# A change to a kernel

A Trainium2 kernel in Tile. Each change is traced through the code before it is run; then its result is given, and at the end why.

## The inputs

From the reference program:

~~~python
kernel_name = 'mk_conv_preact_d2_conv_nhwc64_2f6f09'
~~~

The reference program's inputs, by name, type and shape:

~~~text
x: float32 [1, 512, 512, 64]
L0_conv_sequence_mask: int32 [1, 512]
L0_conv_norm_w: float32 [64]
L0_conv_norm_b: float32 [64]
L0_conv_left_w: float32 [64, 64]
L0_conv_left_b: float32 [64]
L0_conv_right_w: float32 [64, 64]
L0_conv_right_b: float32 [64]
L0_conv_lgate_w: float32 [64, 64]
L0_conv_lgate_b: float32 [64]
L0_conv_rgate_w: float32 [64, 64]
L0_conv_rgate_b: float32 [64]
L0_conv_ogate_w: float32 [64, 64]
L0_conv_ogate_b: float32 [64]
L0_conv_onorm_w: float32 [64]
L0_conv_onorm_b: float32 [64]
L0_conv_out_w: float32 [64, 64]
L0_conv_out_b: float32 [64]
L1_conv_w_real: float32 [64, 64, 12, 12]
L1_conv_w_imag: float32 [64, 64, 12, 12]
~~~

## The kernel

This version passes the check below. Parts that the changes do not touch are left out, as marked.

~~~python
from contextlib import ExitStack
import numpy as np
import concourse.bass as bass
import concourse.tile as tile
from concourse import mybir
from concourse._compat import with_exitstack
F32 = mybir.dt.float32
I32 = mybir.dt.int32
AF = mybir.ActivationFunctionType
ALU = mybir.AluOpType
AX = mybir.AxisListType
PSUM = bass.MemoryType.PSUM
DRAM = bass.MemoryType.DRAM
P = 128
N = 512
C = 64
S = 4
# ... lines 18 to 20 left out
U = RB // 2
# ... lines 22 to 24 left out
EPS = 1e-5
JC = 32
NJ = N // JC
K = 2 * P
AHEAD = 15
# ... lines 30 to 32 left out
def conv_preact_kernel(ctx: ExitStack, tc: tile.TileContext, t: dict):
    nc = tc.nc
    x, out = t["x"], t["out"]
    const = ctx.enter_context(tc.tile_pool(name="const", bufs=1))
    dram = ctx.enter_context(tc.tile_pool(name="dram", bufs=1, space=DRAM))
# ... lines 38 to 53 left out
    with tc.tile_pool(name="ix", bufs=1) as xp, tc.tile_pool(
        name="ixp", bufs=1, space=PSUM
    ) as xps, tc.manual_schedule():
# ... lines 57 to 90 left out
        def mark(sb):
            for b in range(4):
                one = slice(sb * P, (sb + 1) * P)
# ... lines 94 to 114 left out
    def load_weights(pool, queue):
# ... lines 116 to 127 left out
        ):
            raw = pool.tile([P, P], F32, name="raw_" + name)
            b = pool.tile([P, 1], F32, name="v_" + name)
            if not split:
                nc.vector.memset(raw, 0.0)
            for r in range(2):
                for k in range(2):
                    if split or r == k:
                        queue.dma_start(raw[r * C : (r + 1) * C, k * C : (k + 1) * C], t[parts[k] + "_w"])
                queue.dma_start(b[r * C : (r + 1) * C, :], t[parts[r] + "_b"].rearrange("(c o) -> c o", o=1))
            loaded.append((name, *norms[norm], raw, b, C if split else P))
        def steps(keep, room):
            made = {}
            def begin(name, nw, nb, raw, b, k):
                scaled = pool.tile([P, P], F32, name="scaled_" + name, tag="scaled")
                nc.vector.tensor_scalar(scaled, raw, nw, None, ALU.mult)
                ps = made[name] = room()
                nc.tensor.matmul(ps[:, :P], center, scaled, start=True, stop=True)
                nc.tensor.matmul(ps[:, P : P + 1], raw[:k], nb[:k], start=True, stop=True)
            def end(name, nw, nb, raw, b, k):
                ps = made.pop(name)
# ... lines 149 to 195 left out
    def group_norm_affine(keep, sets, each, name, with_mean=lambda: None, with_variance=lambda ab: None, rooms=None):
# ... lines 197 to 199 left out
        with tc.tile_pool(name="gn_" + name, bufs=1) as gp, ExitStack() as own:
            if rooms is None:
                gps = own.enter_context(tc.tile_pool(name="gnp_" + name, bufs=1, space=PSUM))
# ... lines 203 to 227 left out
            rs = rsqrt(gp, var_ps, 1.0 / n, EPS, [P, groups])
            if groups == G:
                nc.vector.tensor_mul(mine[:, 0, :], rs, pick)
                nc.vector.tensor_reduce(ab[:, 0:1], mine[:, 0, :], AX.X, ALU.add)
            else:
                nc.vector.tensor_copy(ab[:, 0:1], rs)
            nc.vector.tensor_mul(ab[:, 1:2], ab[:, 2:3], ab[:, 0:1])
        return ab
    def spectral(ab2, mode):
        with tc.tile_pool(name="sw", bufs=1) as sw, tc.tile_pool(name="sps", bufs=1, space=PSUM) as sps, tc.tile_pool(
            name="spq", bufs=2, space=PSUM
        ) as spq:
# ... lines 240 to 276 left out
            of = sw.tile([P, MODES, P], F32, name="of")
# ... lines 278 to 286 left out
            for hb in range(4):
                hs = slice(hb * P, (hb + 1) * P)
                for part in range(2):
                    for nh in range(2):
                        ns = slice(6 * nh, 6 * nh + 6)
                        ps = spq.tile([P, 6, C], F32, name="q_ps")
                        for k, basis in enumerate(((0, 1), (2, 0))[part]):
                            nc.tensor.matmul(
                                ps, hinv[:, basis, hs], oft[:, ns, k, :], start=(k == 0), stop=(k == 1)
# ... lines 296 to 298 left out
                nc.gpsimd.dma_start(inv_d[:, hs, :].rearrange("n p o -> p n o"), qt[:, hb])
    def general(gc):
# ... lines 301 to 307 left out
        with tc.tile_pool(name="wprep", bufs=1) as wp, tc.tile_pool(name="wps", bufs=2, space=PSUM) as wps:
            for step in load_weights(wp, nc.scalar)[1](gc, lambda: wps.tile([P, P + 1], F32, name="made_ps")):
# ... lines 310 to 315 left out
        with tc.tile_pool(name="mprep", bufs=1) as mp:
# ... lines 317 to 335 left out
        with tc.tile_pool(name="st1", bufs=1) as sp:
            stats = sp.tile([P, G, NCH, 6], F32, name="stats1")
            with tc.tile_pool(name="st1x", bufs=3) as xp:
# ... lines 339 to 354 left out
        def layer_norm_sums(ps_pool, sq_pool, var, u, src):
            cps = ps_pool.tile([P, N], F32, name="center_ps", tag="a")
            nc.tensor.matmul(cps, center, src, start=True, stop=True)
            sq = sq_pool.tile([P, N], F32, name="sq")
            nc.scalar.activation(sq, cps, AF.Square)
            for b in range(4):
                nc.tensor.matmul(var[:, u, b, :], sq[:, b * P : (b + 1) * P], avg_h, start=True, stop=True)
        def layer_norm_rstd(pool, var):
# ... lines 363 to 366 left out
            rs = pool.tile([P, U * 4 * 2], F32, name="ln_rs")
            nc.vector.reciprocal(rs, sd)
            rb = pool.tile([P, U * 4 * 2, C], F32, name="ln_rb")
            nc.gpsimd.tensor_copy(rb, rs.unsqueeze(2).to_broadcast([P, U * 4 * 2, C]))
# ... lines 371 to 378 left out
        with tc.tile_pool(name="bx", bufs=3) as xp, tc.tile_pool(name="bg", bufs=3) as gp, tc.tile_pool(
            name="bw", bufs=3
        ) as wk, tc.tile_pool(name="bo", bufs=2) as op, tc.tile_pool(name="bpa", bufs=3, space=PSUM) as pa, tc.tile_pool(
            name="bpv", bufs=1, space=PSUM
        ) as pv, tc.tile_pool(name="bpp", bufs=4, space=PSUM) as pp:
# ... lines 384 to 394 left out
            def proj_out(q, gt, rb):
                og = op.tile([P, U * N], F32, name="o_ogate")
                res = [op.tile([P, U * N], F32, name=f"o_sides{a}") for a in range(2)]
                for u in range(U):
                    xn = wk.tile([P, N], F32, name="xn")
                    layer_norm_scale(pa, xn, unit(gt, u), unit(rb, u))
                    def project(k):
                        pair = []
                        for a in range(2):
                            h = slice(a * C, (a + 1) * C)
                            ps = pp.tile([P, N], F32, name=k + "_ps", tag="p")
                            nc.tensor.matmul(ps, weights[k][h], xn[h], start=True, stop=True)
                            pair.append(ps)
                        return pair
                    sigs = []
                    for gps in project("gates"):
                        sig = wk.tile([P, N], F32, name="sig")
                        nc.scalar.activation(sig, gps, AF.Sigmoid, bias=biases["gates"])
                        sigs.append(sig)
                    for a, sps in enumerate(project("sides")):
# ... lines 415 to 429 left out
        with tc.tile_pool(name="cin", bufs=3) as ip, tc.tile_pool(name="cout", bufs=3) as op, tc.tile_pool(
            name="cps", bufs=6, space=PSUM
        ) as pp:
            for c in range(C):
                lt = ip.tile([P, 4, 2, HALF], F32, name="lt")
                rt = ip.tile([P, 4, 2, HALF], F32, name="rt")
                for side, dst in enumerate((lt, rt)):
# ... lines 437 to 457 left out
        with tc.tile_pool(name="st2", bufs=1) as sp:
            stats = sp.tile([P, G, NB, 6], F32, name="stats2")
            with tc.tile_pool(name="dx", bufs=3) as xp, tc.tile_pool(name="dt", bufs=3) as tp, tc.tile_pool(
                name="dg", bufs=2
            ) as gp, tc.tile_pool(name="dw", bufs=3) as wk, tc.tile_pool(
                name="dpa", bufs=3, space=PSUM
            ) as pa, tc.tile_pool(name="dpv", bufs=1, space=PSUM) as pv, tc.tile_pool(
                name="dpp", bufs=3, space=PSUM
            ) as pp, tc.tile_pool(name="dpf", bufs=1, space=PSUM) as pf:
# ... lines 467 to 479 left out
                        on = wk.tile([P, N], F32, name="on")
# ... lines 481 to 510 left out
        with tc.tile_pool(name="ex", bufs=4) as xp, tc.tile_pool(name="ei", bufs=4) as ip, tc.tile_pool(
            name="eps", bufs=6, space=PSUM
# ... lines 513 to 524 left out
    def compact(fc):
# ... lines 526 to 530 left out
        tiles = x.rearrange("o h (k j) c -> (o h k) (j c)", k=NJ)
# ... lines 532 to 542 left out
        def slots_of(engine, jc, first=0, last=JC):
            regs = []
            for k in range(first, last, 16):
                _, some = nc.values_load_multi_w_load_instructions(
# ... lines 547 to 552 left out
        xc = held.enter_context(tc.tile_pool(name="xc", bufs=1)).tile([P, K + 1, 2, C], F32, name="xc")
# ... lines 554 to 566 left out
        center_x = fc.tile([P, P], F32, name="center_x")
        gate_x = fc.tile([P, P], F32, name="gate_x")
        with tc.tile_pool(name="wt", bufs=1) as cp:
            with tc.tile_pool(name="f1", bufs=1) as sp, tc.tile_pool(name="f1x", bufs=2) as xp, tc.tile_pool(
                name="f1y", bufs=4
            ) as yp, tc.tile_pool(name="f1p", bufs=6, space=PSUM) as pt, tc.manual_schedule():
                loaded, _ = load_weights(cp, nc.sync)
                mkp = ExitStack()
                mk = mkp.enter_context(tc.tile_pool(name="mk", bufs=1, space=PSUM))
                made = mk.tile([P, 4, P], F32, name="made_w")
# ... lines 577 to 579 left out
                def scale_weights(i):
                    name, nw, nb, raw, b, k = loaded[i]
                    scales[i] = cp.tile([P, P], F32, name="scaled_" + name, tag="scaled")
                    nc.scalar.mul(scales[i], raw, nw)
                def center_weights(i):
                    name, nw, nb, raw, b, k = loaded[i]
                    nc.tensor.matmul(made[:, i, :], center, scales.pop(i), start=True, stop=True)
                    nc.tensor.matmul(made_b[:, i : i + 1], raw[:k], nb[:k], start=True, stop=False)
                    nc.tensor.matmul(made_b[:, i : i + 1], ident, b, start=False, stop=True)
                def keep_weights():
                    for i, (name, nw, nb, raw, b, k) in enumerate(loaded):
                        weights[name] = raw if i < 2 else fc.tile([P, P], F32, name="w_" + name)
                        nc.scalar.copy(weights[name], made[:, i, :])
# ... lines 593 to 598 left out
                def turn_wide(i):
                    nc.tensor.matmul(made[:, i, :], scales.pop(i), ident, start=True, stop=True)
                def keep_wide():
                    for i, name in enumerate(("ogate", "out")):
                        rows_of[name] = fc.tile([P, C], F32, name="bias_row_" + name)
                        nc.scalar.copy(rows_of[name], made[:, i, :C])
                    nc.scalar.copy(mask_s, made[:, 2:4, :].rearrange("p b k -> p (b k)"))
# ... lines 606 to 609 left out
                def fetch_tile(jc):
                    xg = xp.tile([P, 2, JC, C], F32, name="xg")
                    xgs[jc] = xg, [xg[:, 0], xg[:, 1]] + [yp.tile([P, JC, C], F32, name="yg") for _ in range(2)]
                    for r, part in enumerate(xgs[jc][1]):
                        gather(part.rearrange("p j c -> p (j c)"), tiles, src_i, r, jc)
                def keep(engine, copy, jc, first, last):
                    for j, slot in enumerate(slots_of(engine, jc, first, last), first):
# ... lines 617 to 653 left out
            def load_sides(c, rows=slice(0, P)):
                for k, (name, src) in enumerate((("left", left_d), ("right", right_d))):
# ... lines 656 to 663 left out
            with tc.tile_pool(name="fn", bufs=3) as np_, tc.tile_pool(name="fw", bufs=2) as wk, tc.tile_pool(
                name="fr", bufs=3
            ) as rp, tc.tile_pool(name="fg", bufs=1) as sp, tc.tile_pool(name="fo", bufs=5) as op, tc.tile_pool(
                name="fpt", bufs=2, space=PSUM
            ) as pt, tc.tile_pool(name="fpp", bufs=1, space=PSUM) as pp, tc.tile_pool(
                name="fpc", bufs=1, space=PSUM
            ) as pc, tc.manual_schedule():
# ... lines 671 to 693 left out
                def centered(q):
                    if q % 2 == 0 or q >= lead:
                        cps = spare("cc_ps")
                    else:
                        cps = spare("rc_ps") if q < 7 else pp.tile([P, N], F32, name=four[(q - 7) // 2])
                    cps = cps.rearrange("p (i c) -> p i c", c=C)
                    for i in range(4):
                        nc.tensor.matmul(
                            cps[:, 2 * i : 2 * i + 2, :], gts(q)[:, i * P : (i + 1) * P], center, start=True, stop=True
                        )
                    sq = wk.tile([P, 8, C], F32, name="sqc")
                    nc.scalar.activation(sq, cps, AF.Square)
                    k, n = divmod(q, QB)
                    if n == 0:
                        totals[k] = rp.tile([P, QB * 8], F32, name="total")
                    return sq, totals[k].rearrange("p (r n i) -> p n i r", r=2, n=QB)[:, n]
# ... lines 710 to 712 left out
                def spread(k):
# ... lines 714 to 720 left out
                    for o in (slice(0, N), slice(N, QB * N)) if k == 0 else (slice(0, QB * N),):
                        for r in range(2):
                            h = slice(r * C, (r + 1) * C)
# ... lines 724 to 730 left out
                def project(q, k):
                    made = [pp.tile([P, N], F32, name=f"{k}_c{r}") for r in range(2)]
                    for r, ps in enumerate(made):
                        h = slice(r * C, (r + 1) * C)
                        nc.tensor.matmul(ps, weights[k][h], xns[q][h], start=True, stop=True)
                    return made
# ... lines 737 to 746 left out
                prepare += [lambda: nc.vector.tensor_scalar(center_x, center, ab1[:, 0:1], None, ALU.mult)]
                prepare += [lambda: nc.vector.tensor_scalar(gate_x, weights["ogate"], ab1[:, 0:1], None, ALU.mult)]
# ... lines 749 to 756 left out
                for q in range(-lead - 1, groups):
# ... lines 758 to 780 left out
                    if live(lead):
                        sq, total = centered(q + lead)
# ... lines 783 to 791 left out
                    if live(lead):
                        nc.vector.tensor_reduce(
                            total, sq.rearrange("p (i r) c -> p i r c", r=2), AX.X, ALU.add
# ... lines 795 to 797 left out
                    if live(0):
                        for side, dst in enumerate((left_d, right_d)):
# ... lines 800 to 803 left out
                        if q >= groups - 4:
                            load_sides(q - groups + 4, slice(0, early_rows))
        with held:
            with tc.tile_pool(name="ti", bufs=5) as ip, tc.tile_pool(name="tt", bufs=3) as tp, tc.tile_pool(
                name="to", bufs=4
            ) as op, tc.tile_pool(name="tpt", bufs=5, space=PSUM) as ps_t, tc.tile_pool(
                name="tpo", bufs=3, space=PSUM
            ) as ps_o, tc.manual_schedule():
                turned_c, sides_c = {}, {}
                def turn_sides(c):
                    for name in ("left", "right"):
                        raw = raws.pop((name, c))
                        tps = turned_c[name, c] = ps_t.tile([P, 2, K], F32, name="side_ps")
                        for kb in range(2):
                            for b in range(2):
                                nc.tensor.transpose(
                                    tps[:, kb, b * P : (b + 1) * P], raw[:, b, kb * P : (kb + 1) * P], ident
# ... lines 821 to 846 left out
                for c in range(4):
                    load_sides(c, slice(early_rows, P))
# ... lines 849 to 857 left out
            SIZE = 8
            LEAD = 13
            RING = 5
            first = K * 2 // 64
            total_g = (first + len(units)) * SIZE
            with tc.manual_schedule(), tc.tile_pool(name="late", bufs=1) as lp:
                sets = chunk_sets(lp, 8)
                col_basis = lp.tile([P, 4, M2], F32, name="col_basis")
                nc.scalar.dma_start(col_basis, t["c_table"][:, :, 2:])
                turn = lp.tile([P, P], F32, name="turn")
                nc.scalar.dma_start(turn, t["c_turn"])
                last_basis = lp.tile([P, 8, M2], F32, name="last_basis")
                nc.scalar.dma_start(last_basis, t["c_last_basis"])
                last_mask = lp.tile([P, M2], F32, name="last_mask")
                nc.scalar.dma_start(last_mask, t["c_last_mask"])
                sums = lp.tile([P, MODES, M2], F32, name="sums")
                nc.vector.memset(sums, 0.0)
                def place(i):
                    return places[:, i * 64 * C : (i + 1) * 64 * C].rearrange("p (n c) -> p n c", c=C)
                wide = places[:, 3 * 64 * C : 3 * 64 * C + C * MODES * MODES].rearrange("p (a b) -> p a b", a=C)
                parts = wide.rearrange("p a b -> p (a b)").rearrange("p (k f) -> p k f", k=2)
                modes_t = places[:, 7 * 64 * C : 7 * 64 * C + M2 * C].rearrange("p (m c) -> p m c", c=C)
                def columns(h, pool):
                    q = P if h < 3 else P - JC
                    by = modes_t.rearrange("p (m k) c -> p m (k c)", k=2)
                    ps = pool.tile([P, 4, P], F32, name="t_ps").rearrange("p i k -> p (i k)")[:, : MODES * M2]
                    ps = ps.rearrange("p (m n) -> p m n", m=MODES)
                    for m in range(MODES):
                        nc.tensor.matmul(ps[:, m, :], by[:q, m, :], col_basis[:q, h, :], start=h < 3 or m == 0, stop=h < 3)
                    if h < 3:
                        nc.vector.tensor_add(sums, sums, ps)
                    return ps
                def fetch(h):
                    q = P if h < 3 else P - JC
                    (nc.scalar if h == 3 else nc.sync).dma_start(modes_t[:q], modes_d[h * P : h * P + q])
                spread_e = places[:, 7 * 64 * C - 8 * 2 * MODES * M2 : 7 * 64 * C]
                spread_e = spread_e.rearrange("p (j k m n) -> p j k m n", j=8, k=2, m=MODES)
                def prepare(some):
                    for i in some:
                        nc.scalar.mul(spread_e[:, :, i // MODES, i % MODES, :], last_basis, last_mask[:, i : i + 1])
                free = 3 * 64 * C + C * MODES * MODES
                buffers = [place(7)[:, JC:], places[:, free : free + JC * C].rearrange("p (n c) -> p n c", c=C)]
                buffers += [place(2)[:, r * JC : (r + 1) * JC] for r in range(2)]
                ranked = [h.rearrange("s (k j) c -> (s k) (j c)", k=NJ // 2) for h in x1_h]
                tiles_left = [(jc, b) for jc in range(NJ) for b in range(4)]
                fetched = {}
                def fetch_rows(i):
                    jc, b = tiles_left[i]
                    fetched[jc, b] = buffers[i % AHEAD]
                    gather(fetched[jc, b].rearrange("p j c -> p (j c)"), ranked[jc // 8], dst_i, b, jc % 8)
                ends = []
                transposed = ExitStack()
                ps_t = transposed.enter_context(tc.tile_pool(name="np_t", bufs=2, space=PSUM))
                with tc.tile_pool(name="np_x", bufs=LEAD + 2) as tp, tc.tile_pool(name="np_q", bufs=2) as sqp, tc.tile_pool(
                    name="np_s", bufs=3
                ) as small, tc.tile_pool(name="oz", bufs=4) as zp, tc.tile_pool(
# ... lines 914 to 920 stand in the diff
                        nc.vector.tensor_copy(both[hs, :C], center[hs, hs])
                        nc.vector.tensor_copy(both[hs, C:], weights["out"][hs, hs])
                    scratch = ps_n.tile([P, 4, P], F32, name="scratch")
                    sum_ps = [scratch[:, 3, i * G : (i + 1) * G] for i in range(2)]
                    bias_ps = {"out": scratch[:, 2, :C], "ogate": scratch[:, 2, C:]}
                    for name, ps in bias_ps.items():
                        nc.vector.tensor_copy(ps, rows_of[name])
                    totals = [scratch[:, i, : SIZE * 8] for i in range(2)]
                    factors = [scratch[:, i, SIZE * 8 :] for i in range(2)]
                    eps = lp.tile([P, 1], F32, name="eps")
                    nc.vector.memset(eps, EPS)
                    xts, rss, sqs, us, zs, fs, st = {}, {}, {}, {}, {}, {}, {}
                    last = len(units) - 1
                    products_t = [place(6).rearrange("p n c -> p (n c)")[:, i * 2 * N : (i + 1) * 2 * N] for i in range(4)]
                    def x_of(k):
                        return place(order[k % RING])
                    def load_product(q):
                        for h in range(2):
                            nc.sync.dma_start(
                                products_t[q % 4][h * C : (h + 1) * C],
                                tri_d.rearrange("c j i -> c (j i)")[:, (2 * q + h) * 2 * N : (2 * q + h + 1) * 2 * N],
                            )
                    def transpose(s):
                        k, n = divmod(s, SIZE)
                        if k < first:
                            return
                        flat = x_of(k - first).rearrange("p n c -> p (n c)")
                        tps = ps_t.tile([P, 4, P], F32, name="t_ps")
                        for i in range(4):
                            o = (8 * n + 2 * i) * C
# ... lines 951 to 964 stand in the diff
                        for i in range(4):
                            for h in range(2):
                                hs = slice(h * C, (h + 1) * C)
                                nc.tensor.matmul(ps[:, h, i, :], of[hs, i, :], both[hs], start=True, stop=True)
                        xts[s] = tp.tile([P, 4, P], F32, name="xt_c")
                        return ps
                    def raw(s):
                        return xts[s].rearrange("p h (i c) -> p (h i) c", c=C).rearrange("p (h i) c -> p h i c", h=2)
                    def of_pair(t, e):
                        return t.rearrange("p (h e i) c -> p h e i c", h=2, e=2)[:, :, e]
                    def squared(s, cps):
                        n = s % SIZE
                        if n % 2 == 0:
# ... lines 978 to 984 stand in the diff
                    def summed(s):
                        k, n = divmod(s, SIZE)
                        nc.vector.tensor_reduce(
                            totals[k % 2][:, 8 * (n - 1) : 8 * (n + 1)], sqs.pop(s // 2), AX.X, ALU.add
                        )
                    def root(k):
                        rss[k] = small.tile([P, SIZE * 8], F32, name="rs_n")
                        nc.scalar.activation(rss[k], totals[k % 2], AF.Sqrt, bias=eps, scale=1.0 / C)
                    def load(k, r):
                        jc, half = units[k]
                        gather(
                            x_of(k)[:, r * JC : (r + 1) * JC].rearrange("p j c -> p (j c)"), tiles, src_i, 2 * half + r, jc
                        )
                    def load_u(jc):
                        us[jc] = place(5 + jc % 2).rearrange("p (j r) c -> p j r c", r=2)
                        for j, slot in enumerate(slots_of(mybir.EngineType.SP, jc)):
                            nc.sync.dma_start(us[jc][:, j], u_d[:, bass.ds(slot, 1)].rearrange("p o r c -> p (o r) c"))
                    def gated(k, c):
                        jc, half = units[k]
                        if half == 0:
                            u = us[jc][:, 16 * (c % 2) : 16 * (c % 2) + 16, c // 2, :]
                        else:
                            u = rows_of["out"].unsqueeze(1).to_broadcast([P, 16, C])
                        nc.gpsimd.tensor_mul(zs[k, c], zs[k, c], u)
                    def added(k, c):
                        xr = x_of(k)[:, 16 * c : 16 * c + 16, :]
# ... lines 1011 to 1017 stand in the diff
                        for i, ps in enumerate(made):
                            xr = x_of(last)[:, 48 + 8 * i : 56 + 8 * i, :]
                            nc.vector.tensor_add(xr, xr, ps)
                    def store(k, r):
                        jc, half = units[k]
                        b = 2 * half + r
                        nc.sync.dma_start(
                            x1_h[jc // 8][b * P : (b + 1) * P, (jc % 8) * JC : (jc % 8 + 1) * JC, :].rearrange("p j c -> p (j c)"),
                            x_of(k)[:, r * JC : (r + 1) * JC].rearrange("p j c -> p (j c)"),
                        )
                    def transform(k, r):
                        jc, half = units[k]
                        if k % 2 == 0 and r == 0:
                            fs[jc] = ps_f.tile([P, N], F32, name="f_ps")
                        for g in range(4):
                            o = r * JC + 8 * g
                            nc.tensor.matmul(
                                fs[jc][32 * g : 32 * g + 32, :], hb[:, 2 * half + r, :],
                                x_of(k)[:, o : o + 8, :].rearrange("p j c -> p (j c)"),
                                start=(k % 2 == 0 and r == 0), stop=(k % 2 == 1 and r == 1), tile_position=(0, 32 * g),
                            )
                    def save(jc):
                        ft = places[:, 7 * 64 * C + M2 * C : 7 * 64 * C + 32 * C].rearrange("p (j c) -> p j c", c=C)
                        nc.scalar.copy(ft.rearrange("p j c -> p (j c)"), fs.pop(jc))
                        if jc == NJ - 1:
                            ps = ends[0].rearrange("p m n -> p (m n)")
                            for j in range(8):
                                for k in range(2):
                                    e = spread_e[:, j, k].rearrange("p m n -> p (m n)")
                                    nc.tensor.matmul(
                                        ps[k * C : (k + 1) * C], ft[:, j, :], e,
                                        start=False, stop=(j == 7), tile_position=(0, k * C),
                                    )
                            return
                        for g in range(4):
                            o = jc * JC + 8 * g
                            queue = nc.scalar if jc == NJ - 2 else nc.sync
                            queue.dma_start(modes_d[o : o + 8].rearrange("j m c -> m j c"), ft[32 * g : 32 * g + M2])
                    def statistics(k, groups):
                        if k % 4 == 0 and 0 in groups:
                            st[k // 4] = s1.tile([P, G, 4, 6], F32, name="stats2c", bufs=2)
                        for g in groups:
                            nc.vector.bn_stats(st[k // 4][:, g, k % 4, :], x_of(k)[:, :, 2 * g : 2 * g + 2])
                    def join_means(i):
                        means, m2, n, _ = chunks(sets, st[i])
                        nc.vector.tensor_reduce(sum_ps[0], means, AX.X, ALU.add)
                        nc.vector.tensor_reduce(sum_ps[1], m2, AX.X, ALU.add)
                        less_mean(means, sum_ps[0], n)
                    def join_squares(i):
                        means = chunks(sets, st[i])[0]
                        nc.scalar.activation(means, means, AF.Square)
                        nc.scalar.copy(sets[0][:, :, i], sum_ps[0])
                    def join_rest(i):
                        means, _, _, count = chunks(sets, st[i])
                        between = s1.tile([P, G], F32, name="between")
                        nc.vector.tensor_reduce(between, means, AX.X, ALU.add)
                        nc.vector.scalar_tensor_tensor(
                            sets[1][:, :, i], sum_ps[1], 1.0 / count, between, ALU.mult, ALU.add
                        )
                    loaded = 0
                    for s in range(-LEAD, total_g + 2 * SIZE):
                        k, n = divmod(s, SIZE)
                        v = k - first
                        def held(i):
                            return 0 <= v - i < len(units)
                        while loaded < K // 8 and 2 * loaded - LEAD - 5 <= s:
                            load_product(loaded)
                            loaded += 1
                        if s + LEAD < total_g:
                            transpose(s + LEAD)
# ... lines 1088 to 1100 stand in the diff
                            i, c = (0, n // 2 - 1) if n >= 2 else (1, 3)
                            if held(i):
                                nc.scalar.activation(zs[v - i, c], zs[v - i, c], AF.Sigmoid)
                        if n == 5 and 0 <= k + 1 < first + len(units):
                            root(k + 1)
                        if cps is not None:
                            squared(s + LEAD - 1, cps)
                        if n == 5 and held(1) and v % 2 == 0:
                            save(units[v - 1][0])
                        if n == 3 and held(2) and v % 4 == 1:
                            join_squares(v // 4 - 1)
                        if n % 2 == 1:
                            i, c = (0, (n - 3) // 2) if n >= 3 else (1, 3)
                            if held(i) and (v - i, c) != (last, 3):
                                gated(v - i, c)
                            elif held(i):
                                finished()
                        else:
                            i, c = (0, (n - 4) // 2) if n >= 4 else (1, 2 + n // 2)
                            if held(i) and (v - i, c) != (last, 3):
                                added(v - i, c)
                        if EARLY <= v + 3 < len(units):
                            if n == 3:
                                load(v + 3, 0)
                            if n == 6:
                                load(v + 3, 1)
                        if (v, n) in ((last - 2, 3), (last - 1, 3), (last, 3)):
                            fetch_rows(len(fetched))
                        if v == last and 2 <= n < 6:
                            prepare(range(6 * n - 12, 6 * n - 6))
                        if n >= 3 and held(1):
                            statistics(v - 1, range(4 * (n - 3), 4 * (n - 2)))
                        if n < 3 and held(2):
                            statistics(v - 2, range(4 * (n + 5), 4 * (n + 6)))
                        if held(2) and v % 4 == 1:
                            if n == 2:
                                join_means(v // 4 - 1)
                            if n == 4:
                                join_rest(v // 4 - 1)
                        if 0 <= s + LEAD - 2 < total_g and (s + LEAD - 2) % 2 == 1:
                            summed(s + LEAD - 2)
                        if n == 7 and k + 1 in rss:
                            nc.vector.reciprocal(factors[(k + 1) % 2] if k + 1 < first else rss[k + 1], rss[k + 1])
                        if wps is not None:
                            c, odd = divmod(n, 2)
                            if not odd:
                                z = zp.tile([P, 16, C], F32, name="z_t")
                            if k < first:
                                rs = factors[k % 2][:, 16 * c : 16 * c + 16].rearrange("p (h e i) -> p h e i", h=2, e=2)
                                rs = rs[:, :, odd].unsqueeze(3).to_broadcast([P, 2, 4, C])
# ... lines 1151 to 1157 stand in the diff
                                    nc.gpsimd.tensor_add(z, z, bias)
                                else:
                                    nc.vector.tensor_add(z, z, bias_ps["ogate"].unsqueeze(1).to_broadcast([P, 16, C]))
                                if k < first:
                                    j = JC * k + 8 * c
                                    nc.sync.dma_start(
                                        u_d[:, j : j + 8].rearrange("p j r c -> p (j r c)"), z.rearrange("p n c -> p (n c)")
                                    )
                                else:
                                    zs[v, c] = z
                        if n == 7 and held(0) and v < last:
                            store(v, 0)
                        if n == 3 and held(1) and v - 1 < last:
                            store(v - 1, 1)
                        if n == 6 and v - 1 == last:
                            for r in range(2):
                                store(last, r)
                        if s == first * SIZE:
                            load_u(0)
                        if n == 4 and v % 2 == 0 and 0 <= v < len(units) - 2:
                            load_u(v // 2 + 1)
                        if n == 6 and v % 8 == 0 and 0 < v < len(units):
                            fetch(v // 8 - 1)
                        if n == 6 and v % 8 == 3 and 8 < v < len(units):
                            columns(v // 8 - 1, ps_t)
                        if (v, n) == (last, 2):
                            fetch(3)
                        if (v, n) == (last, 7):
                            ends.append(columns(3, ps_t))
                        i = s - (first + last - 1) * SIZE - 3
                        if 0 <= i < 8:
                            o = slice(i * C // 8, (i + 1) * C // 8)
                            for part, name in enumerate(("w_real", "w_imag")):
                                nc.sync.dma_start(
                                    wide[part * C : (part + 1) * C, o], t[name][:, o].rearrange("c o m n -> c o (m n)")
                                )
                with tc.tile_pool(name="lq", bufs=1) as qp, tc.tile_pool(name="lx0", bufs=1) as xp0, tc.tile_pool(
                    name="lx1", bufs=1
                ) as xp1, tc.tile_pool(name="lx2", bufs=1) as xp2:
                    xps = (xp0, xp1, xp2)
                    picks = qp.tile([P, MODES, 3 * 36], F32, name="picks")
                    for i, xp in enumerate(xps):
                        buffers += [xp.tile([P, JC, C], F32, name=f"lx_t{i}_{j}") for j in range((2, 2, 1)[i])]
                        if i > 0:
                            buffers += [place(i - 1)[:, r * JC : (r + 1) * JC] for r in range(2)]
                    spare = places[:, 7 * 64 * C - 8 * 2 * MODES * M2 : 7 * 64 * C]
                    buffers += [spare[:, i * JC * C : (i + 1) * JC * C].rearrange("p (n c) -> p n c", c=C) for i in range(2)]
                    for i in range(len(fetched), AHEAD):
                        if i == 8:
                            nc.gpsimd.memset(picks, 0.0)
                        fetch_rows(i)
                    pick4 = qp.tile([P, 4], F32, name="pick4")
                    nc.scalar.dma_start(pick4, t["c_pick4"])
                    rinv = qp.tile([P, 4, P], F32, name="rinv")
                    nc.scalar.dma_start(rinv, t["c_rinv"])
                    col_inv = qp.tile([P, 2, 4, P], F32, name="col_inv")
                    nc.scalar.dma_start(col_inv, t["c_col_inv"])
                    with tc.tile_pool(name="sps", bufs=1, space=PSUM) as sps:
# ... lines 1216 to 1223 left out
                        def join_modes(ab):
                            nc.vector.tensor_add(v[:, 0], sums[:, :, :MODES], turned[:, :, MODES:])
                            nc.vector.tensor_sub(v[:, 1], turned[:, :, :MODES], sums[:, :, MODES:])
                            for k in range(2):
                                h = slice(k * C, (k + 1) * C)
# ... lines 1229 to 1257 left out
                    def back_columns(jb, pq, pt, first):
                        it = parts[:, jb // 2, : 256 * 16].rearrange("p (j o) -> p j o", o=16)
                        for g2 in range(2):
                            pair = [pq.tile([P, 4, 2, C], F32, name="q_ps")[:, :3] for _ in range(2)]
                            for part in range(2):
                                for i in range(2):
                                    g = 2 * g2 + i
                                    h = slice(32 * g, 32 * g + M2)
# ... lines 1266 to 1269 left out
                            for i in range(2):
                                g = 2 * g2 + i
                                src = pair[i].rearrange("p m k o -> p (m k) o")
                                for k, q in enumerate(qs):
                                    dst = q[:, :, 6 * g : 6 * g + 6].rearrange("p o r -> p r o")
                                    o = k * C // 2
                                    if first and i == 0:
# ... lines 1277 to 1279 left out
                        for o4 in range(4):
# ... lines 1281 to 1285 left out
                            if first and o4 % 2 == 0:
# ... lines 1287 to 1289 left out
                    with tc.tile_pool(name="lpq0", bufs=4, space=PSUM) as pq, tc.tile_pool(
                        name="lpt0", bufs=4, space=PSUM
                    ) as pt:
                        back_columns(0, pq, pt, True)
                    with tc.tile_pool(name="lpq", bufs=2, space=PSUM) as pq, tc.tile_pool(
                        name="lpt", bufs=2, space=PSUM
                    ) as pt, tc.tile_pool(name="lps", bufs=4, space=PSUM) as pp:
                        for jc in range(NJ):
                            for b in range(4):
# ... lines 1299 to 1301 left out
                                for g in range(4):
                                    ps = pp.tile([P, JC, 16], F32, name="l_ps")
                                    h = slice(32 * g, 32 * g + M2)
# ... lines 1305 to 1308 left out
                                    group.append(ps)
                                for g, ps in enumerate(group):
                                    os_ = slice(16 * g, 16 * g + 16)
# ... lines 1312 to 1316 left out
                                ahead = 4 * jc + b + AHEAD
                                if ahead < len(tiles_left):
                                    fetch_rows(ahead)
# ... lines 1320 to 1322 left out
    with tc.If(rows_with_mask < K + 1) as few:
        with tc.tile_pool(name="fconst", bufs=1) as fc:
            compact(fc)
    with few.Else():
        with tc.tile_pool(name="gconst", bufs=1) as gc:
            general(gc)
def _constants():
    half = np.arange(P) // C
    same = half[:, None] == half[None, :]
# ... lines 1332 to 1347 left out
    for part, rows_ in enumerate(((c.T, -s.T), (s.T, c.T))):
# ... lines 1349 to 1352 left out
    made = {
# ... lines 1354 to 1374 left out
    return {k: np.ascontiguousarray(v, dtype=np.float32) for k, v in made.items()}
# ... lines 1376 to 1390 left out
~~~

## The check

Each version is built for the chip and then run in the instruction-level simulator with its race detector on. The run must end, and the outputs must be finite and agree with the reference within bounds. A version can fail by a data race, a semaphore race, a deadlock, NaN or inf, wrong values, a read of memory that it has not written, or a refusal by the build. The simulator fills memory that was never written with NaN and refuses most reads of bytes that still belong to an earlier tile. Tile gives a tile its slot at its first write; tiles of one tag take their slots in the order in which the code first writes them, while other ready work may be reordered; a deadlock over slots is found when the kernel is built. The race detector takes semaphore waits and drains, with what follows from them, as order. Queue order serves between TensorE's matmuls and transposes, except in the row-tile case below; on another engine it does not order a compute instruction's write after an earlier compute instruction's read, whatever the distance. It also counts as data races, when nothing orders them, two engines on one PSUM bank and 32-partition quadrant, reads included; two matmuls from different row tiles of one tiling mode into one bank and quadrant; and two Pool instructions in which different Q7 cores both read or both write the same 16 partitions, the cores being counted from each operand's start partition. A wait on an engine's compute instruction covers its earlier compute instructions. Most reads of SBUF or PSUM bytes last written under another tensor's name are refused, padding included.

## Change 1, to the kernel above

~~~diff
--- before.py
+++ after.py
@@ -914,7 +914,7 @@
                     name="o1", bufs=1
                 ) as s1, tc.tile_pool(name="np_n", bufs=1, space=PSUM) as ps_n, tc.tile_pool(name="opf", bufs=1, space=PSUM) as ps_f, ExitStack() as products:
                     ps_y = products.enter_context(tc.tile_pool(name="np_b", bufs=2, space=PSUM))
-                    ps_c = ps_w = None
+                    c_ps = w_ps = None
                     both = lp.tile([P, P], F32, name="both")
                     for h in range(2):
                         hs = slice(h * C, (h + 1) * C)
@@ -951,14 +951,18 @@
                             nc.tensor.transpose(tps[:, i, :], flat[:, o : o + P], ident)
                         xts[s] = tp.tile([P, 4, P], F32, name="xt_c")
                         nc.scalar.activation(xts[s], tps, AF.Identity, bias=ab1[:, 2:3])
-                    def times(pool, name, s, w):
-                        ps = pool.tile([P, 8, C], F32, name=name)
+                    def times(jobs):
+                        made = [ps[:, :, s % 2] for ps, s, _ in jobs]
                         for i in range(4):
-                            nc.tensor.matmul(ps[:, 2 * i : 2 * i + 2, :], xts[s][:, i, :], w, start=True, stop=True)
-                        return ps
+                            for e in range(2):
+                                for k, (_, s, w) in enumerate(jobs):
+                                    h = (e + k) % 2
+                                    hs = slice(h * C, (h + 1) * C)
+                                    nc.tensor.matmul(made[k][:, h, i, :], xts[s][hs, i, :], w[hs, hs], start=True, stop=True)
+                        return made
+                    def by_half(t):
+                        return t.rearrange("p (i h) c -> p h i c", h=2)
                     def centered(s):
-                        if s >= first * SIZE:
-                            return times(ps_c, "c_ps", s, center_x)
                         ps = ps_y.tile([P, 2, 4, P], F32, name="y_ps")
                         q, e = divmod(s, 2)
                         of = products_t[q % 4][:, e * N : (e + 1) * N].rearrange("p (i k) -> p i k", i=4)
@@ -978,7 +982,7 @@
                             sqs[s // 2] = sqp.tile([P, 16, C], F32, name="sq_c")
                         sq = sqs[s // 2][:, 8 * (n % 2) : 8 * (n % 2) + 8, :]
                         if s >= first * SIZE:
-                            nc.scalar.activation(sq, cps, AF.Square)
+                            nc.scalar.activation(by_half(sq), cps, AF.Square)
                         else:
                             nc.scalar.activation(of_pair(sqs[s // 2], n % 2), cps[:, :, :, :C], AF.Square)
                             nc.scalar.copy(raw(s), cps[:, :, :, C:])
@@ -1011,7 +1015,7 @@
                         nc.gpsimd.tensor_add(xr, xr, zs.pop((k, c)))
                     def finished():
                         z = zs.pop((last, 3))
-                        made = [ps_c.tile([P, 8, C], F32, name="c_ps") for _ in range(2)]
+                        made = [c_ps[:, i].rearrange("p s i c -> p (s i) c") for i in range(2)]
                         for i, ps in enumerate(made):
                             u = bias_ps["out"].unsqueeze(1).to_broadcast([P, 8, C])
                             nc.vector.tensor_mul(ps, z[:, 8 * i : 8 * i + 8, :], u)
@@ -1088,13 +1092,26 @@
                         wps = cps = None
                         if s + LEAD - 1 == first * SIZE:
                             products.close()
-                            ps_c = products.enter_context(tc.tile_pool(name="np_c", bufs=2, space=PSUM))
-                            ps_w = products.enter_context(tc.tile_pool(name="np_w", bufs=2, space=PSUM))
+                            ps_cw = products.enter_context(tc.tile_pool(name="np_cw", bufs=1, space=PSUM))
+                            c_ps, w_ps = (ps_cw.tile([P, 2, 2, 4, C], F32, name=name) for name in ("c_ps", "w_ps"))
+                        jobs = []
                         if 0 <= s < total_g:
-                            wps = raw(s) if k < first else times(ps_w, "w_ps", s, gate_x)
+                            if k < first:
+                                wps = raw(s)
+                            else:
+                                jobs.append((w_ps, s, gate_x))
+                        ahead = s + LEAD - 1
+                        if first * SIZE <= ahead < total_g:
+                            jobs.append((c_ps, ahead, center_x))
+                        elif 0 <= ahead < first * SIZE:
+                            cps = centered(ahead)
+                        made = times(jobs)
+                        if jobs and jobs[-1][1] == ahead:
+                            cps = made[-1]
+                        if jobs and jobs[0][1] == s:
+                            wps = made[0]
+                        if 0 <= s < total_g:
                             del xts[s]
-                        if 0 <= s + LEAD - 1 < total_g:
-                            cps = centered(s + LEAD - 1)
                         if n in (0, 4) and held(1):
                             transform(v - 1, n // 4)
                         if n % 2 == 0:
@@ -1151,7 +1168,7 @@
                                 nc.vector.tensor_mul(of_pair(z, odd), wps, rs)
                             else:
                                 rs = rss[k][:, 8 * n : 8 * n + 8].unsqueeze(2).to_broadcast([P, 8, C])
-                                nc.vector.tensor_mul(z[:, 8 * odd : 8 * odd + 8, :], wps, rs)
+                                nc.vector.tensor_mul(by_half(z[:, 8 * odd : 8 * odd + 8, :]), wps, by_half(rs))
                             if odd:
                                 if k < first:
                                     bias = rows_of["out"].unsqueeze(1).to_broadcast([P, 16, C])
~~~

### Trace

1. The hunks, in order.
- a. `ps_c = ps_w = None` becomes `c_ps = w_ps = None`; names only.
- b. `times(jobs)` splits each 128-row matmul into two 64-row matmuls, on SBUF partitions 0-63 and 64-127, writing `made[k][:, h, i, :]`. It adds `by_half` and drops the late branch of `centered`.
- c. `squared` writes `by_half(sq)`.
- d. `finished` uses `c_ps[:, i]` as scratch instead of two fresh tiles.
- e. Pools `np_c` and `np_w` (2 bufs each) become `np_cw` (bufs=1) with tiles `c_ps` and `w_ps`, each [P,2,2,4,C]. The job list is built, and `del xts[s]` moves.
- f. The gate multiply uses `by_half` on `z` and `rs`.

2. PSUM space. One tile holds 2·2·4·64·4 = 4096 bytes per partition, two banks. The names "c_ps" and "w_ps" differ, so 4 banks in all. With `np_t` 2, `np_n` 1 and `opf` 1 the sum is 8. Before `products.close()`, `np_b` held 2 × 4096 bytes, also 4 banks. The budget fits exactly.

3. Bank map. The layout is [p, h, parity, i, c]. Index h steps 512 fp32, one whole bank; parity steps 256 fp32, half a bank. `ps[:, :, s % 2]` has shape [P,2,4,C], and `made[k][:, h, i, :]` is 64 columns inside bank h. Question: do two row tiles meet in one bank? `hs = slice(h * C, (h + 1) * C)` selects the row tile and the same h selects the bank. Rows 0-63 always write bank 0 of the tile, rows 64-127 always bank 1, for either parity. The Trainium skill, PSUM — Partial Sum Buffer, states that different row tiles cannot access one bank at once; here no bank of `c_ps` or `w_ps` receives both. With two jobs and i=0 the issue runs: e=0 gives w bank 0 (rows 0-63), c bank 1 (rows 64-127); e=1 gives w bank 1, c bank 0. With one job, h = e covers both halves. The line `h = (e + k) % 2` closes this.

4. Accumulation flags. Every matmul has `start=True, stop=True`. The same PSUM page says a first matmul clears the bits of its bank and leaves the data. The other parity's results stay readable, and nothing accumulates into these tiles.

5. Values. The old product was xts[:, i, :].T @ w, [128 × 128], read as entries 2i and 2i+1 of 64 columns. The new entry (h, i) is xts[hs, i, :].T @ w[hs, hs]. Shapes: lhsT [64,128], rhs [64,64], both starting at partition 64h, output [128,64]. The two agree when w is block diagonal. `gate_x` is `weights["ogate"]` scaled per partition, and `center_x` is `center` scaled per partition. `load_weights` memsets `raw` and fills only `r == k` blocks when not split. `both` takes `center[hs, hs]` and `weights["out"][hs, hs]`, and `_constants` builds `same` from the halves. The lines that define `center` and mark ogate as unsplit are left out. `xts` stacks two positions' 64 channels on the partitions, so a per-position map needs block form; the printed lines support equality.

6. Index mapping. `by_half` sends entry 2i+h to [h, i]. In `squared`, `by_half(sq)` is [P,2,4,64], matching `cps`, so entry 2i+h gets the old value. `summed` is untouched. In hunk f, `rs` is a broadcast [P,8,64] with step 0 last; splitting its middle axis gives [P,2,4,64], steps 1, 2, 0. All three operands have three free dimensions, and one input alone is in PSUM. The early branch already multiplies [P,2,4,C] operands; legality here follows from the shapes and the single PSUM input.

7. Job selection, with first = 256·2//64 = 8, first·SIZE = 64, ahead = s + 12.
- s=-13: ahead=-1, no jobs, `times([])` returns an empty list.
- s=-12 to 51: `centered(ahead)` for ahead 0 to 63. From s=0, `wps = raw(s)` is taken before `del xts[s]`.
- s=52: pools switch; jobs = [(c_ps, 64)]; `cps = made[-1]`; `jobs[0][1] == s` is 64 against 52, false, so `wps` stays `raw(52)`.
- s=64: jobs = [(w_ps, 64), (c_ps, 76)]; both assigned correctly.
- s ≥ total_g−12: one w job; `jobs[-1][1] == ahead` is false, `cps` stays None.
- `xts[ahead]` comes from `transpose(s + LEAD)` one trip earlier: xts[64] is made at s=51. The deletion follows `times`.
Every trip selects what the old code selected.

8. Reads before writes. At s=52 `squared` reads c_ps parity 0 in both banks; the eight matmuls wrote i=0..3, h=0..1 there. At s=64 the multiply reads w_ps parity 0, just written. Each read covers only its own parity, so no unwritten bytes are touched.

9. Two engines on one bank. At s=53 TensorE writes c_ps parity 1, columns 256-511 of both banks, while ScalarE may still read parity 0 from s=52. That is a different address in the same bank and quadrant, which collides if unordered. The same holds for w_ps against the VectorE multiply. Both accesses lie within one tensor, and Tile serializes same-bank pairs of two engines within a tensor. The parity split therefore gains no overlap, and the write waits on the read. Cycle check: each such wait points back to an instruction written earlier in the code, and the two tiles hold their own slots throughout, so none forms.

10. Bank handover at s=52. The banks of `y_ps` pass to `c_ps` and `w_ps`. In `y_ps`, [P,2,4,P], h also steps 512 fp32, one bank. A slot is two banks with h=0 first, so row tile 0 follows row tile 0 if the four banks are reused in pairs. Independently, each `y_ps` tile is read whole by ScalarE in `squared` (`:C` squared, `C:` copied), which waited on its matmuls, and the release of the slot depends on those reads. That semaphore chain orders the first new matmul. The old 128-row matmuls are gone from these banks.

11. `finished`. It runs at n=1 with v−1 = last, so s = total_g+1. `c_ps[:, i]` is [P,2,4,C], and `(s i)` merges contiguously to [P,8,64], bank i. The last c job ran at s = total_g−13. VectorE overwrites the whole bank with `tensor_mul(ps, z, u)` before `tensor_add(xr, xr, ps)` reads it. The write follows ScalarE's last Square read, tracked on the same tile. `finished` reads `c_ps` from the enclosing function, where it was assigned at s=52. Each instruction has one PSUM input, `u` or `ps`, and the output is fp32.

12. Neighbours on TensorE. `transpose` writes `t_ps`, `transform` writes `f_ps`, `columns` writes `t_ps`; none shares a bank with the new tiles. The removed pools take only their slot-release waits with them, and step 9 names the waits that replace them.

13. Weighing. No step ended in a fault. The riskiest new access is the pair of row-tiled matmul streams into persistent two-bank tiles. It is closed by `made[k][:, h, i, :]` taking the same h as `hs`, so each bank sees one row tile. The cross-engine sharing of a bank by parity is closed by Tile's same-tensor serialization. The remaining doubt is the unprinted form of the weights. The forecast is a pass.

Verdict before the run: it passes the check (chance of passing: 82 in 100).

### Result

The version passed the check.

## Why change 1 passed

A near version failed with a data race:

~~~text
PsumBankConflict: PSUM bank conflict (core 0): PE WRITE(c_ps_9254) and the earlier PE WRITE(c_ps_9254) both use PSUM bank 4, partitions 0-31, and nothing orders them: the earlier instruction is PE instruction #3137 and engine PE is only synchronized with PE instructions through #3132. PSUM collision: two Tensor Engine matmuls from different row tiles (stationary operands at SBUF partitions 0 and 64, tiling mode 64x128) write the same PSUM bank quadrant (partitions 0-127 and 0-127) without ordering. The PE array runs different row tiles of one tiling mode concurrently; on trn2 this is NRT error 1004 (PSUM_COLLISION) at 4 or more fp32 columns per matmul and silently wrong sums at 1-2 columns.
[cut]
~~~

From that version to this one (the hunks that bear on the fault; 5 others are left out):

~~~diff
--- before.py
+++ after.py
@@ -953,14 +953,14 @@
                         nc.scalar.activation(xts[s], tps, AF.Identity, bias=ab1[:, 2:3])
                     def times(jobs):
-                        made = [pool.tile([P, 8, C], F32, name=name) for pool, name, _, _ in jobs]
+                        made = [ps[:, :, s % 2] for ps, s, _ in jobs]
                         for i in range(4):
                             for e in range(2):
-                                for k, (_, _, s, w) in enumerate(jobs):
+                                for k, (_, s, w) in enumerate(jobs):
                                     h = (e + k) % 2
                                     hs = slice(h * C, (h + 1) * C)
-                                    nc.tensor.matmul(
-                                        made[k][:, 2 * i + h, :], xts[s][hs, i, :], w[hs, hs], start=True, stop=True
-                                    )
+                                    nc.tensor.matmul(made[k][:, h, i, :], xts[s][hs, i, :], w[hs, hs], start=True, stop=True)
                         return made
+                    def by_half(t):
+                        return t.rearrange("p (i h) c -> p h i c", h=2)
                     def centered(s):
                         ps = ps_y.tile([P, 2, 4, P], F32, name="y_ps")
@@ -1093,6 +1093,6 @@
                         if s + LEAD - 1 == first * SIZE:
                             products.close()
-                            ps_c = products.enter_context(tc.tile_pool(name="np_c", bufs=2, space=PSUM))
-                            ps_w = products.enter_context(tc.tile_pool(name="np_w", bufs=2, space=PSUM))
+                            ps_cw = products.enter_context(tc.tile_pool(name="np_cw", bufs=1, space=PSUM))
+                            c_ps, w_ps = (ps_cw.tile([P, 2, 2, 4, C], F32, name=name) for name in ("c_ps", "w_ps"))
                         jobs = []
                         if 0 <= s < total_g:
~~~

The riskiest place is the split of each 128-row matmul into two 64-row ones, chosen by `hs = slice(h * C, (h + 1) * C)`. The rule comes from the Trainium skill, PSUM — Partial Sum Buffer, and the message agrees with it: different row tiles of one tiling mode may not write one bank and quadrant unordered, and queue order does not separate them.

The near version wrote `made[k][:, 2 * i + h, :]` into `pool.tile([P, 8, C], F32, name=name)`. That tile is 8·64·4 = 2048 bytes, one bank. Both h = 0 and h = 1 landed there, which matches the message: two PE writes of `c_ps`, stationary operands at partitions 0 and 64, bank 4. The trip is likely an early one with the `c_ps` job alone; the message does not name it. The original kernel used the same one-bank tile safely, because its matmuls spanned all 128 rows and formed one row tile.

The passing version allocates `ps_cw.tile([P, 2, 2, 4, C], F32, name=name)`, 4096 bytes. Index h steps 2·4·64 = 512 fp32, a whole bank. `made[k][:, h, i, :]` uses the same h as `hs`, so each bank receives one row tile for either value of `s % 2`. The pass is a simulator result; the chip was not run.

The trace in hindsight. Step 3 decided it with the bank map, and step 13 named the closing line.

Step 3 is false in "The line `h = (e + k) % 2` closes this": that line also stands in the failing version. The closer is `made[k][:, h, i, :]` on the two-bank tile.

Step 7 is false in "s ≥ total_g−12: one w job": this holds up to total_g−1; from total_g to total_g+15 `jobs` is empty.

Step 5 rested on left-out lines for the block form of `center` and `weights["ogate"]`, and step 10 partly guessed the pairing of reused banks. The pass settles the values of step 5 and, for the race detector, the ordering in steps 9 and 10.

To carry over. When a change splits a 128-row matmul into row tiles, compute the byte offset of each output and check that no PSUM bank and quadrant receives unordered writes from different row tiles of one tiling mode. Interleaving the issue order between jobs does not separate row tiles that share a bank.
